# A change to a kernel

A Trainium2 kernel in raw Bass. Each change is traced through the code before it is run; then its result is given, and at the end why.

## The inputs

From the reference program:

~~~python
kernel_name = 'mk_gnn_preln_d2_gnn_r32_5f2463'
~~~

The reference program's inputs, by name, type and shape:

~~~text
x: float32 [3125, 128]
src: int32 [103125]
dst: int32 [103125]
edge_weight: float32 [103125]
L0_gnn_W_S_w: float32 [128, 128]
L0_gnn_W_S_b: float32 [128]
L0_gnn_W_N_w: float32 [128, 128]
L0_gnn_W_N_b: float32 [128]
L1_gnn_Wq: float32 [128, 128]
L1_gnn_bq: float32 [128]
L1_gnn_Wk: float32 [128, 128]
L1_gnn_bk: float32 [128]
L1_gnn_Wv: float32 [128, 128]
L1_gnn_bv: float32 [128]
L1_gnn_Ws: float32 [128, 128]
L1_gnn_bs: float32 [128]
~~~

## The kernel

This version passes the check below. Parts that the changes do not touch are left out, as marked.

~~~python
from contextlib import ExitStack
import numpy as np
import concourse.bass as bass
from concourse import mybir
ALU = mybir.AluOpType
ACT = mybir.ActivationFunctionType
AX = mybir.AxisListType.X
F32 = mybir.dt.float32
BF16 = mybir.dt.bfloat16
I32 = mybir.dt.int32
P = 128
N = 3125
D = 128
E = 103125
NT = -(-N // P)
NP = NT * P
# ... lines 17 to 27 left out
QN = 32
NQ = NP // (2 * QN)
NB = -(-NQ // 4)
NW = 2 * NB
WG = [(0, 4), (4, 6), (10, 6), (16, 6), (22, 4)]
KEYS = 2 * NT
GP = 8
NG = QN // GP
FIELDS = 5
F_KEY, F_LO, F_W = 0, 1, 2
assert sum(n for _, n in WG) == NW and all(n % 2 == 0 for _, n in WG)
# ... lines 39 to 51 stand in the diff
LOOP_FROM, LOOPS = 3, (NT - 4) // RING
LOOP_TO = LOOP_FROM + LOOPS * RING
STEPS = NT + 3
assert sum(n for _, n in SG) == NT and NSG % 2 == 0 and LOOP_TO < NT
TG = [(a, min(4, NT - a)) for a in range(0, NT, 4)]
FD = 640
NF = NP // FD
FH = FD // 2
def build_gnn(nc, x, dst, dst_next, dst_rows, samples, src, edge_weight, ids, consts, slow_iota,
              ws_t, wn_t, wq, wk, wv, wskip, b_s, b_n, bq, bk, bv, b_skip, out):
    outer = ExitStack()
    with outer:
        def sem(name):
            return outer.enter_context(nc.semaphore(name))
        def sb(stack, name, shape, dt=F32):
            return stack.enter_context(nc.sbuf_tensor(name, shape, dt))
        records = nc.dram_tensor("records", (EP + TAIL, REC), BF16).ap()
        gt = nc.dram_tensor("gt", (NT, P, NT, P), F32).ap()
        wt = nc.dram_tensor("wt", (NT, P, NT, P), F32).ap()
        bank = [outer.enter_context(nc.psum_tensor(f"bank{i}", [P, 2, 512], F32)) for i in range(4)]
        def ps(i):
# ... lines 73 to 79 stand in the diff
        bcol = sb(outer, "bcol", [P, 4])
        brow = sb(outer, "brow", [P, 3, D])
        ident = sb(outer, "ident", [P, P])
# ... lines 83 to 85 left out
        rstd = sb(outer, "rstd", [P, NT])
        flag = sb(outer, "flag", [1, 1], I32)
        eps_col = sb(outer, "eps_col", [P, 1])
        WS_, WN_, WQ_, WK_, WV_, WX_ = range(6)
        kt3 = kT[:].rearrange("p (t f) -> p t f", t=NT)
        hT3 = hT[:].rearrange("p (t f) -> p t f", t=NT)
        qt3 = qT[:].rearrange("p (t f) -> p t f", t=NT)
        stage_end = sem("stage_end")
        s_samp, s_dst, s_src, s_w, s_const, s_x, s_wts = (
            sem(n) for n in ("s_samp", "s_dst", "s_src", "s_w", "s_const", "s_x", "s_wts"))
# ... lines 96 to 113 left out
        s_init = sem("s_init")
        s_tab = sem("s_tab")
        s_var = sem("s_var")
        s_std = sem("s_std")
        s_xn = sem("s_xn")
        s_tp = sem("s_tp")
        s_hT = sem("s_hT")
        s_hn = sem("s_hn")
# ... lines 122 to 129 stand in the diff
        s1 = ExitStack()
        win_stack = ExitStack()
        xt = sb(win_stack, "xt", [P, FIELDS, NB * P], BF16)
        lo_tab = sb(win_stack, "lo_tab", [P, P, QN], BF16)
        key_tab = sb(win_stack, "key_tab", [P, KEYS, QN], BF16)
        ctab = sb(s1, "ctab", [P, 2 * P + KEYS])
# ... lines 136 to 165 left out
        s2 = ExitStack()
        oh_lo = sb(s2, "oh_lo", [P, 2, P, QN], BF16)
# ... lines 168 to 173 stand in the diff
        f_src = sb(s2f, "f_src", [P, EC])
# ... lines 175 to 181 left out
        s2f.close()
# ... lines 183 to 210 stand in the diff
        mbc = sb(s4, "mbc", [P, 2, P])
        rden = sb(s4, "rden", [P, 2, 1])
        pre = sb(s4, "pre", [P, 2, D])
# ... lines 214 to 220 stand in the diff
        sub_done, exp_done, p_done, num_ready, rd_ready, pre_ready = (
            sem(n) for n in ("sub_done", "exp_done", "p_done", "num_ready", "rd_ready", "pre_ready"))
        pos_ready, pos_step, elu_exp, out_ready = (sem(n) for n in ("pos_ready", "pos_step", "elu_exp", "out_ready"))
        out_st = [sem("out_st0"), sem("out_st1")]
# ... lines 225 to 230 left out
            return xin[:, :, f, :].rearrange("p b (s e) -> p b s e", s=2)
# ... lines 232 to 237 stand in the diff
            sp.dma_start(ctab[:], consts).then_inc(s_const, 16)
            sp.dma_start(nid[:], ids).then_inc(s_const, 16)
# ... lines 240 to 251 left out
            for i, b in enumerate((b_n, bv, b_skip)):
                sp.dma_start(brow[:, i, :], b.rearrange("(a f) -> a f", a=1).to_broadcast([P, D])).then_inc(s_wts, 16)
            sp.wait_ge(s_rec, 1)
# ... lines 255 to 268 stand in the diff
                sp.dma_start(f_w[:], edge_weight.rearrange("(p c) -> p c", p=P)).then_inc(fs_load, 16)
                sp.dma_start(f_dnum[:], slow_iota).then_inc(fs_load, 16)
                fq = FD // P
                with sp.Fori(0, NF) as c:
                    with sp.Fori(0, NT) as h:
                        sp.wait_ge(fs_ev, (c * NT + h) * 4 + 8)
                        for table, k in ((gt, 0), (wt, 1)):
                            sp.dma_start(
                                table[bass.ds(c * fq, fq), :, bass.ds(h, 1), :].rearrange("b p h n -> p (b h) n"),
# ... lines 278 to 310 stand in the diff
                    rows = min(P, N - t * P)
# ... lines 312 to 319 stand in the diff
                    store_rows(i * RING + k, k % 2)
            for t in range((NT - 5) // RING * RING, NT):
# ... lines 322 to 325 left out
        def _(pool):
            pool.memset(xs[:, NT - 1, :], 0.0).then_inc(s_x0, 1)
            pool.memset(ones[:], 1.0).then_inc(s_init, 1)
# ... lines 329 to 335 stand in the diff
                for k in range(a, a + n):
                    pool.indirect_dma_start(chunk[:, k, :], None, dst_rows,
                                            bass.IndirectOffsetOnAxis(first_i[:, k:k + 1], 0)).then_inc(s_chunk[g], 16)
# ... lines 339 to 346 left out
            end_stage(pool, 1)
# ... lines 348 to 360 stand in the diff
                for a, n in SG:
                    part = sm[:, v, a * P:(a + n) * P].rearrange("p (h d) -> p h d", d=P)
# ... lines 363 to 382 left out
            for t in range(LOOP_TO, STEPS):
                pool_step(t, t % RING, (t - 3) // 2)
        @block.scalar
# ... lines 386 to 392 stand in the diff
            for g, (a, n) in enumerate(WG):
                act.wait_ge(s_chunk[g], 16 * n)
                nc.scalar.copy(chunk_f[:, a:a + n, :], chunk[:, a:a + n, :]).then_inc(s_cast, 1)
# ... lines 396 to 404 left out
            for n, (a, k) in enumerate(TG):
                for t in range(a, a + k):
# ... lines 407 to 417 stand in the diff
                               ps(4 + b % 2).bitcast(BF16)[:, 0:FIELDS * P].rearrange("p (f n) -> p f n", f=FIELDS)
                               ).then_inc(s_xtev, 1)
# ... lines 420 to 425 stand in the diff
                with act.Fori(0, NF) as c:
                    with act.Fori(0, NT) as h:
                        act.wait_ge(fs_mm, c * NT + h + 1)
                        act.wait_ge(fs_free, c * NT + h + 1)
                        for a in range(2):
# ... lines 431 to 479 stand in the diff
                    w, s = (v - 1) % RING, t - 1
                    act.wait_ge(mb_ready, s + 1)
                    act.wait_ge(sub_done, s * NSG + NSG)
# ... lines 483 to 505 left out
        def _(dve):
            steps = [0]
            def step(ins):
                ins.then_inc(v_step, 1)
                steps[0] += 1
                dve.wait_ge(v_step, steps[0])
# ... lines 512 to 515 left out
            for g, (a, n) in enumerate(WG):
# ... lines 517 to 521 left out
                dve.wait_ge(v_step, steps[0])
# ... lines 523 to 529 stand in the diff
            dve.wait_ge(s_src, 16)
            step(V.tensor_scalar(t_i[:], src_i[:], P - 1, None, ALU.bitwise_and))
# ... lines 532 to 540 left out
            def layernorm(k):
                step(V.tensor_reduce(mean[:], xs[:], AX, ALU.add))
                step(V.tensor_scalar(mean[:], mean[:], 1.0 / D, None, ALU.mult))
                step(V.tensor_tensor(kt3, xs[:], mean[:].unsqueeze(2).to_broadcast([P, NT, D]), ALU.subtract))
                step(V.tensor_tensor(qt3, kt3, kt3, ALU.mult))
                V.tensor_reduce(rstd[:], qt3, AX, ALU.add).then_inc(s_var, 1)
                dve.wait_ge(s_std, k)
                step(V.reciprocal(mean[:], rstd[:]))
                V.tensor_tensor(kt3, kt3, mean[:].unsqueeze(2).to_broadcast([P, NT, D]), ALU.mult).then_inc(s_xn, 1)
# ... lines 550 to 564 left out
            dve.wait_ge(s_std, 1)
# ... lines 566 to 573 stand in the diff
                V.tensor_tensor(hv[:, a:a + k, 0:D], ps(2 + n % 2)[:, 0:k * D].rearrange("p (t f) -> p t f", f=D),
                                brow[:, 0:1, :].to_broadcast([P, k, D]), ALU.add).then_inc(s_hnev, 1)
# ... lines 576 to 587 left out
            V.tensor_reduce(badsum[:], bad[:], AX, ALU.add).then_inc(s_bad, 1)
            dve.wait_ge(s_badsum, 1)
            V.tensor_scalar(flag[:], ps(6)[0:1, 0:1], 1.0, None, ALU.min).then_inc(s_flag, 1)
# ... lines 591 to 596 stand in the diff
# ... lines 597 to 604 left out
                with dve.Fori(0, NF):
                    with dve.Fori(0, NT):
                        with dve.Fori(0, EC) as t:
# ... lines 608 to 612 left out
                            V.tensor_scalar(f_od[:, 1, :], f_dnum[:], f_dst[:, bass.ds(t, 1)], f_w[:, bass.ds(t, 1)],
                                            ALU.is_equal, ALU.mult).then_inc(fs_oh, 1)
# ... lines 615 to 654 stand in the diff
                dve.wait_ge(s_ready, t * NSG + g + 1)
                V.tensor_tensor(sm[:, v, a * P:(a + n) * P], score_bank(g)[:, 0:n * P],
# ... lines 657 to 710 left out
            for t in range(LOOP_TO, STEPS):
                dve_step(t, t % RING, t // RING)
# ... lines 713 to 725 stand in the diff
                if n >= 2:
                    pe.wait_ge(s_hT, n - 1)
                for j in range(k):
                    ins = T.transpose(ps(n % 2)[:, j * P:(j + 1) * P], kt3[:, a + j, :], ident[:])
                ins.then_inc(s_tp, 1)
            pe.wait_ge(s_wts, 16 * 12)
            for n, (a, k) in enumerate(TG):
# ... lines 733 to 735 left out
                for j in range(k):
# ... lines 737 to 742 stand in the diff
                    if b >= 2:
                        pe.wait_ge(s_xtev, b - 1)
                    for f in range(FIELDS):
# ... lines 746 to 756 stand in the diff
# ... lines 757 to 764 left out
                with pe.Fori(0, NF) as c:
                    with pe.Fori(0, NT) as h:
                        edge_column(True, c * NT + h)
# ... lines 768 to 842 stand in the diff
                pe.wait_ge(masked, t * NSG + g + 1)
                for j in range(n):
                    ins = T.matmul(score_bank(g)[:, j * P:(j + 1) * P], kT[:, (a + j) * P:(a + j + 1) * P],
                                   qT[:, bass.ds(t * P, P)], start=True, stop=True)
                ins.then_inc(s_ready, 1)
            def values(t, v, g):
                a, n = SG[g]
                pe.wait_ge(p_done, RING * NSG + t * NSG + g + 1)
# ... lines 851 to 857 stand in the diff
            def pe_step(t, v):
                now, before, two = live(t), live(t - 1), live(t - 2)
# ... lines 860 to 930 left out
~~~

## The check

Each version is built for the chip and then run in the instruction-level simulator with its race detector on. The run must end, and the outputs must be finite and agree with the reference within bounds. A version can fail by a data race, a semaphore race, a deadlock, NaN or inf, wrong values, a read of memory that it has not written, or a refusal by the build. The simulator fills memory that was never written with NaN and refuses most reads of bytes that still belong to an earlier tile. The race detector takes semaphore waits and drains, with what follows from them, as order. Queue order serves between TensorE's matmuls and transposes, except in the row-tile case below; on another engine it does not order a compute instruction's write after an earlier compute instruction's read, whatever the distance. It also counts as data races, when nothing orders them, two engines on one PSUM bank and 32-partition quadrant, reads included; two matmuls from different row tiles of one tiling mode into one bank and quadrant; and two Pool instructions in which different Q7 cores both read or both write the same 16 partitions, the cores being counted from each operand's start partition. A wait on an engine's compute instruction covers its earlier compute instructions. Most reads of SBUF or PSUM bytes last written under another tensor's name are refused, padding included.

## Change 1, to the kernel above

~~~diff
--- before.py
+++ after.py
@@ -39,13 +39,14 @@
 assert EC * P == EP and NQ % 2 == 0 and GP * KEYS <= 512 and 2 * SLOTS == P
 BIG = 2.0 ** 100
 SMALL = 2.0 ** 60
+PC = [(a, min(4, NT - a)) for a in range(0, NT, 4)]
+NPC = len(PC)
+SLOTS0 = 2 * NG
+assert NPC < SLOTS0 and NPC % 2 == 1 and NT % 2 == 1
 HC = 5
 NC = NT // HC
 CW = HC * P
-CA = 3 * P
-LB = 5
-NL = NT // LB
-assert NC * HC == NT and NL * LB == NT
+assert NC * HC == NT
 SG = [(0, 7), (7, 6), (13, 6), (19, 6)]
 NSG = len(SG)
 RING = 4
@@ -73,7 +74,7 @@
             return bank[i // 2][:, i % 2, :]
         xs = sb(outer, "xs", [P, NT, D])
         hT = sb(outer, "hT", [P, NP])
-        hv = sb(outer, "hv", [P, NT, D + 1])
+        hv = sb(outer, "hv", [P, NT, D])
         kT = sb(outer, "kT", [P, NP])
         qT = sb(outer, "qT", [P, NP])
         wts = sb(outer, "wts", [P, 6, D])
@@ -122,8 +123,6 @@
         s_hnev = sem("s_hnev")
         s_xt = sem("s_xt")
         s_xtev = sem("s_xtev")
-        s_skip = sem("s_skip")
-        s_skipev = sem("s_skipev")
         def end_stage(eng, k):
             eng.drain().then_inc(stage_end, 1)
             eng.wait_ge(stage_end, 5 * k)
@@ -168,6 +167,8 @@
         oh_key = sb(s2, "oh_key", [P, 2, 4, KEYS, QN], BF16)
         gst = sb(s2, "gst", [P, 2, NT, P])
         wst = sb(s2, "wst", [P, 2, NT, P])
+        wsb = sb(s2, "wsb", [P, 2, 4 * P])
+        hvb = sb(s2, "hvb", [P, 2, D])
         s2.close()
         s2f = ExitStack()
         f_dst = sb(s2f, "f_dst", [P, EC])
@@ -183,28 +184,29 @@
         win_stack.close()
         s_credit = sem("s_credit")
         onehot = sem("onehot")
-        part3 = sem("part3")
+        pool_part = sem("pool_part")
         groups = sem("groups")
         evacs = sem("evacs")
         st = [sem("st0"), sem("st1")]
         fs_load, fs_exp, fs_cvt, fs_num, fs_oh, fs_used, fs_mm, fs_ev, fs_st, fs_free = (
             sem(n) for n in ("fs_load", "fs_exp", "fs_cvt", "fs_num", "fs_oh", "fs_used", "fs_mm", "fs_ev", "fs_st", "fs_free"))
+        s34 = ExitStack()
+        vals = sb(s34, "vals", [P, NT, D + 1])
         s3 = ExitStack()
-        wload = sb(s3, "wload", [P, NL, LB, CW])
-        wsb = sb(s3, "wsb", [P, 5, CW])
+        xn = sb(s3, "xn", [P, 2, HC, D])
+        sq = sb(s3, "sq", [P, HC, D])
+        hc = sb(s3, "hc", [P, CW])
+        ln_c = sb(s3, "ln_c", [P, 3, HC])
         s3.close()
-        wl = [sem(f"wl{k}") for k in range(NL)]
-        turned = sem("turned")
-        wevac_a = sem("wevac_a")
-        wevac_v = sem("wevac_v")
-        l0_mm = sem("l0_mm")
-        agg_ready = sem("agg_ready")
-        agg_out = sem("agg_out")
-        s_r0, s_x1, s_kq, s_kqev, s_v, s_vev, s_qb = (
-            sem(n) for n in ("s_r0", "s_x1", "s_kq", "s_kqev", "s_v", "s_vev", "s_qb"))
+        s3.close()
+        turned, l0_ev, l0_mm, l0_add, hvb_ready, acc_mm, acc_ev = (
+            sem(n) for n in ("turned", "l0_ev", "l0_mm", "l0_add", "hvb_ready", "acc_mm", "acc_ev"))
+        fs_wl = [sem("fs_wl0"), sem("fs_wl1")]
+        r_turned, ln_step, sq_ready, ln_var, ln_std, ln_done, xn_turned, hc_ready = (
+            sem(n) for n in ("r_turned", "ln_step", "sq_ready", "ln_var", "ln_std", "ln_done", "xn_turned", "hc_ready"))
+        k_mm, q_mm, v_mm, skip_mm, proj_a, proj_v, s_qb = (
+            sem(n) for n in ("k_mm", "q_mm", "v_mm", "skip_mm", "proj_a", "proj_v", "s_qb"))
         s4 = ExitStack()
-        gl_sb = sb(s4, "gl_sb", [P, RING, NT * P])
-        sm = sb(s4, "sm", [P, RING, NT * P])
         mx = sb(s4, "mx", [P, P])
         mcol = sb(s4, "mcol", [P, 1])
         diag = sb(s4, "diag", [P, P])
@@ -214,7 +216,10 @@
         pos = sb(s4, "pos", [P, 2, D])
         neg = sb(s4, "neg", [P, 2, D])
         res = sb(s4, "res", [P, 2, D])
+        sm = sb(s4, "sm", [P, RING, NT * P])
+        gl_sb = sb(s4, "gl_sb", [P, RING, NT * P])
         s4.close()
+        s34.close()
         gl = [sem(f"gl{k}") for k in range(RING)]
         s_ready, masked, mx_ready, mt_ready, m_ready, dg_ready, mb_ready, mbc_ready = (
             sem(n) for n in ("s_ready", "masked", "mx_ready", "mt_ready", "m_ready", "dg_ready", "mb_ready", "mbc_ready"))
@@ -232,6 +237,8 @@
         def win_field(cell):
             return win4[:, :, 0:SLOTS, cell].rearrange("p (b s) e -> p b s e", s=2)
         chunk_f = chunk[:].bitcast(F32)
+        def pair(i):
+            return bank[i][:].rearrange("p a b -> p (a b)")
         @block.sync
         def _(sp):
             sp.dma_start(samp_i[:], samples.to_broadcast([P, NCH])).then_inc(s_samp, 16)
@@ -255,14 +262,19 @@
             sp.dma_start(records[0:EP, :].rearrange("(p c) f -> p c f", p=P), rec[:]).then_inc(s_recst, 16)
             sp.dma_start(records[EP:EP + TAIL, :], rpad[:].bitcast(BF16)).then_inc(s_recst, 16)
             sp.wait_ge(s_recst, 32)
-            for s, n in ((groups, 2 * NG), (evacs, 4), (turned, NT), (l0_mm, 5), (masked, 2),
-                         (wevac_a, 1), (wevac_v, 1), (agg_out, 2), (num_ready, RING), (mbc_ready, 1),
-                         (sub_done, 2 * NSG), (p_done, RING * NSG), (pre_ready, 2), (out_ready, 2),
-                         (out_st[0], 16), (out_st[1], 16), (fs_used, 1), (fs_ev, 4), (fs_free, 1)):
+            for s, n in ((groups, 2 * NG), (evacs, 4), (st[0], 16), (st[1], 16), (turned, NPC + 1), (l0_ev, 2),
+                         (l0_mm, 2), (l0_add, NPC + 2), (num_ready, RING), (mbc_ready, 1), (sub_done, 2 * NSG),
+                         (p_done, RING * NSG), (pre_ready, 2), (out_ready, 2), (out_st[0], 16), (out_st[1], 16),
+                         (fs_used, 1), (fs_ev, 4), (fs_free, 1)):
                 sp.sem_inc(s, n)
             sp.wait_ge(s_flag, 1)
             slow = sp.value_load(flag[0:1, 0:1], min_val=0, max_val=1)
             end_stage(sp, 1)
+            def load_w(t, v):
+                tile = sp.snap(t) if not isinstance(t, int) else t
+                sp.wait_ge(turned, NPC * t + 1)
+                sp.dma_start(wst[:, v, :, :].rearrange("p h n -> p (h n)"),
+                             wt[bass.ds(tile, 1), :, :, :].rearrange("b p h n -> (b p) (h n)")).then_inc(fs_wl[v], 16)
             with sp.If(slow):
                 sp.dma_start(f_i[:, 0, :], dst.rearrange("(p c) -> p c", p=P)).then_inc(fs_load, 16)
                 sp.dma_start(f_i[:, 1, :], src.rearrange("(p c) -> p c", p=P)).then_inc(fs_load, 16)
@@ -278,33 +290,30 @@
                                 f_g[:, k, :].rearrange("p (b n) -> p b n", n=P)).then_inc(fs_st, 16)
                         sp.wait_ge(fs_st, (c * NT + h) * 32 + 32)
                         sp.sem_inc(fs_free, 1)
+                with sp.Fori(0, NT // 2) as i:
+                    load_w(i * 2, 0)
+                    load_w(i * 2 + 1, 1)
+                load_w(NT - 1, 0)
             with sp.Else():
                 def store_tile(i, v):
                     tile = sp.snap(i * 2 + v)
                     sp.wait_ge(evacs, 4 + (i * 2 + v + 1) * (4 * NG))
-                    for table, buf in ((gt, gst), (wt, wst)):
-                        sp.dma_start(table[bass.ds(tile, 1), :, :, :].rearrange("b p h n -> (b p) (h n)"),
-                                     buf[:, v, :, :].rearrange("p h n -> p (h n)")).then_inc(st[v], 16)
+                    sp.dma_start(gt[bass.ds(tile, 1), :, :, :].rearrange("b p h n -> (b p) (h n)"),
+                                 gst[:, v, :, :].rearrange("p h n -> p (h n)")).then_inc(st[v], 16)
                 with sp.Fori(0, NT // 2) as i:
                     store_tile(i, 0)
                     store_tile(i, 1)
                 store_tile(NT // 2, 0)
-                sp.wait_ge(st[0], 32 * (NT // 2 + 1))
-                sp.wait_ge(st[1], 32 * (NT // 2))
+                sp.wait_ge(st[0], 16 + 16 * (NT // 2 + 1))
+                sp.wait_ge(st[1], 16 + 16 * (NT // 2))
             end_stage(sp, 2)
-            with sp.Fori(0, NC) as c:
-                first_tile = sp.snap(c * HC)
-                for k in range(NL):
-                    sp.wait_ge(turned, c * NT + LB * (k + 1))
-                    sp.dma_start(
-                        wload[:, k, :, :],
-                        wt[LB * k:LB * (k + 1), :, bass.ds(first_tile, HC), :].rearrange("b p h n -> p b (h n)"),
-                    ).then_inc(wl[k], 16)
-            end_stage(sp, 3)
             def load_g(t, v):
                 tile = t if isinstance(t, int) else sp.snap(t)
                 sp.wait_ge(p_done, (t + 1) * NSG)
                 sp.dma_start(gl_sb[:, v, :], gt[bass.ds(tile, 1), :, :, :].rearrange("b p h n -> (b p) (h n)")).then_inc(gl[v], 16)
+            for t in range(RING):
+                load_g(t, t)
+            end_stage(sp, 3)
             def store_rows(t, u):
                 sp.wait_ge(out_ready, 2 + t + 1)
                 if isinstance(t, int):
@@ -312,8 +321,7 @@
                     sp.dma_start(out[t * P:t * P + rows, :], res[0:rows, u, :]).then_inc(out_st[u], 16)
                 else:
                     sp.dma_start(out[bass.ds(sp.snap(t * P), P), :], res[:, u, :]).then_inc(out_st[u], 16)
-            for t in range(RING + 1):
-                load_g(t, t % RING)
+            load_g(RING, 0)
             with sp.Fori(0, (NT - 5) // RING) as i:
                 for k in range(RING):
                     load_g(i * RING + k + 5, (k + 5) % RING)
@@ -329,7 +337,6 @@
             pool.memset(rpad[:, 0:1], float(PAD_NODE)).then_inc(s_init, 1)
             pool.memset(rpad[:, 1:REC // 2], 0.0).then_inc(s_init, 1)
             pool.memset(rec32[:, :, 3], 0.0).then_inc(s_init, 1)
-            pool.memset(hv[:, :, D:D + 1], 1.0).then_inc(s_init, 1)
             pool.memset(eps_col[:], EPS).then_inc(s_init, 1)
             for g, (a, n) in enumerate(WG):
                 pool.wait_ge(s_idx, g + 1)
@@ -348,13 +355,18 @@
             with pool.If(slow):
                 pass
             with pool.Else():
-                with pool.Fori(0, NQ // 2) as i:
-                    for u in range(2):
-                        pool.wait_ge(onehot, (i * 2 + u) * 4 + 1)
-                        pool.tensor_tensor(oh_key[:, u, 3, :, :], oh_key[:, u, 0, :, :],
-                                           xt[:, F_W + 2:F_W + 3, bass.ds((i * 2 + u) * QN, QN)].to_broadcast([P, KEYS, QN]),
-                                           ALU.mult).then_inc(part3, 1)
+                def times(t, u, w):
+                    pool.tensor_tensor(oh_key[:, u, 1 + w, :, :], oh_key[:, u, 0, :, :],
+                                       xt[:, F_W + w:F_W + w + 1, bass.ds((t * 2 + u) * QN, QN)].to_broadcast([P, KEYS, QN]),
+                                       ALU.mult).then_inc(pool_part, 1)
+                with pool.Fori(0, NT) as t:
+                    pool.wait_ge(onehot, t * 7 + 1)
+                    times(t, 0, 2)
+                    pool.wait_ge(onehot, t * 7 + 5)
+                    times(t, 1, 2)
+                    times(t, 1, 1)
             end_stage(pool, 2)
+            pool.memset(vals[:, :, D:D + 1], 1.0)
             end_stage(pool, 3)
             def subtract_max(t, v):
                 pool.wait_ge(mbc_ready, 1 + t + 1)
@@ -386,7 +398,10 @@
         def _(act):
             act.wait_ge(s_w, 16)
             nc.scalar.activation(w_in[:], w_in[:], ACT.Exp, scale=-1.0).then_inc(s_ewx, 1)
-            act.wait_ge(s_init, 6)
+            act.wait_ge(s_const, 32)
+            nc.scalar.copy(lo_tab[:], ctab[:, 0:P].unsqueeze(2).to_broadcast([P, P, QN])).then_inc(s_tab, 1)
+            nc.scalar.copy(key_tab[:], ctab[:, 2 * P:2 * P + KEYS].unsqueeze(2).to_broadcast([P, KEYS, QN])).then_inc(s_tab, 1)
+            act.wait_ge(s_init, 5)
             act.wait_ge(s_x, 32)
             for t in range(NT):
                 nc.scalar.activation(kt3[:, t, :], xs[:, t, :], ACT.Identity, accum_out=nmean[:, t:t + 1]).then_inc(s_sum, 1)
@@ -407,11 +422,16 @@
                     ins = nc.scalar.activation(kt3[:, t, :], xs[:, t, :], ACT.Relu, bias=nmean[:, t:t + 1],
                                                scale=mean[:, t:t + 1])
                 ins.then_inc(s_xn, 1)
-            def relu_turned(first_count):
+            def copy_turned():
                 for n, (a, k) in enumerate(TG):
-                    act.wait_ge(s_tp, first_count + n + 1)
-                    nc.scalar.activation(hT[:, a * P:(a + k) * P], ps(n % 2)[:, 0:k * P], ACT.Relu).then_inc(s_hT, 1)
-            relu_turned(0)
+                    act.wait_ge(s_tp, n + 1)
+                    nc.scalar.copy(hT[:, a * P:(a + k) * P], ps(n % 2)[:, 0:k * P]).then_inc(s_hT, 1)
+            copy_turned()
+            act.wait_ge(s_wts, 16 * 12)
+            for j, (a, k) in enumerate(PC):
+                act.wait_ge(acc_mm, j + 1)
+                nc.scalar.activation(kT[:, a * P:(a + k) * P], ps(6 + j % 2)[:, 0:k * P], ACT.Identity,
+                                     bias=bcol[:, 0:1]).then_inc(acc_ev, 1)
             for b in range(NB):
                 act.wait_ge(s_xt, b + 1)
                 nc.scalar.copy(xt[:, :, b * P:(b + 1) * P],
@@ -420,6 +440,15 @@
             act.wait_ge(s_flag, 1)
             slow = act.value_load(flag[0:1, 0:1], min_val=0, max_val=1)
             end_stage(act, 1)
+            def act_hv(s, w):
+                act.wait_ge(l0_mm, NPC * s + 1)
+                nc.scalar.copy(hvb[:, w, :], hv[:, bass.ds(s, 1), :].rearrange("p t f -> p (t f)")).then_inc(hvb_ready, 1)
+            def act_piece(s, w, j):
+                n = PC[j][1] * P
+                at = (w + j) % 2
+                act.wait_ge(turned, NPC + 1 + NPC * s + j + 1)
+                act.wait_ge(l0_mm, NPC * s + j + 1)
+                nc.scalar.copy(wsb[:, at, 0:n], ps(4 + at)[:, 0:n]).then_inc(l0_ev, 1)
             with act.If(slow):
                 act.wait_ge(fs_load, 64)
                 nc.scalar.activation(f_w[:], f_w[:], ACT.Exp, scale=-1.0).then_inc(fs_exp, 1)
@@ -431,49 +460,66 @@
                             nc.scalar.activation(f_g[:, 0, a * FH:(a + 1) * FH], ps(a)[:, 0:FH], ACT.Identity,
                                                  bias=-SMALL, scale=BIG).then_inc(fs_ev, 1)
                             nc.scalar.copy(f_g[:, 1, a * FH:(a + 1) * FH], ps(2 + a)[:, 0:FH]).then_inc(fs_ev, 1)
+                def act_turn(s, w):
+                    act_hv(s, w)
+                    for j in range(NPC):
+                        act_piece(s, w, j)
+                with act.Fori(0, NT // 2) as i:
+                    act_turn(i * 2, 0)
+                    act_turn(i * 2 + 1, 1)
+                act_turn(NT - 1, 0)
             with act.Else():
-                def evacuate(i, v):
-                    if not (isinstance(i, int) and i == 0):
-                        act.wait_ge(st[v], i * 32)
-                    for u in range(2):
-                        for g in range(NG):
-                            act.wait_ge(groups, 2 * NG + ((i * 2 + v) * 2 + u) * NG + g + 1)
-                            def place(buf):
-                                half = buf[:, v, :, u * 2 * QN:(u + 1) * 2 * QN].rearrange("p h (s n) -> p n s h", s=2)
-                                return half[:, g * GP:(g + 1) * GP, :, :]
-                            def pairs(i):
-                                return ps(i)[:, 0:GP * KEYS].rearrange("p (j s h) -> p j s h", j=GP, s=2)
-                            nc.scalar.activation(place(gst), pairs(g % 2), ACT.Identity, bias=-SMALL,
-                                                 scale=BIG).then_inc(evacs, 1)
-                            nc.scalar.copy(place(wst), pairs(2 + g % 2)).then_inc(evacs, 1)
-                evacuate(0, 0)
-                evacuate(0, 1)
-                with act.Fori(1, NT // 2) as i:
-                    evacuate(i, 0)
-                    evacuate(i, 1)
-                evacuate(NT // 2, 0)
+                def evacuate(t, v, uses, j):
+                    u, g = j // NG, j % NG
+                    if j == 0:
+                        act.wait_ge(st[v], uses * 16 + 16)
+                        act.wait_ge(turned, NPC * t + 1)
+                    act.wait_ge(groups, 2 * NG + t * SLOTS0 + j + 1)
+                    def place(buf):
+                        half = buf[:, v, :, u * 2 * QN:(u + 1) * 2 * QN].rearrange("p h (s n) -> p n s h", s=2)
+                        return half[:, g * GP:(g + 1) * GP, :, :]
+                    def pairs(i):
+                        return ps(i)[:, 0:GP * KEYS].rearrange("p (j s h) -> p j s h", j=GP, s=2)
+                    nc.scalar.activation(place(gst), pairs(g % 2), ACT.Identity, bias=-SMALL, scale=BIG).then_inc(evacs, 1)
+                    nc.scalar.copy(place(wst), pairs(2 + g % 2)).then_inc(evacs, 1)
+                def act_tile(t, v, uses, before):
+                    for j in range(SLOTS0):
+                        evacuate(t, v, uses, j)
+                        if before and j == 0:
+                            act_hv(t - 1, 1 - v)
+                        if before and j < NPC:
+                            act_piece(t - 1, 1 - v, j)
+                act_tile(0, 0, 0, False)
+                with act.Fori(0, NT // 2) as i:
+                    act_tile(i * 2 + 1, 1, i, True)
+                    act_tile(i * 2 + 2, 0, i + 1, True)
+                act_hv(NT - 1, 0)
+                for j in range(NPC):
+                    act_piece(NT - 1, 0, j)
             end_stage(act, 2)
-            with act.Fori(0, NC) as c:
-                for b in range(NT):
-                    act.wait_ge(turned, NT + c * NT + b + 1)
-                    act.wait_ge(l0_mm, c * NT + b + 1)
-                    nc.scalar.copy(wsb[:, b % 5, CA:CW], ps(2 * (b % 2) + 1)[:, 0:CW - CA]).then_inc(wevac_a, 1)
-                act.wait_ge(agg_ready, c + 1)
-                nc.scalar.activation(kT[:, bass.ds(c * CW, CA)], ps(4)[:, 0:CA], ACT.Relu,
-                                     bias=bcol[:, 0:1]).then_inc(agg_out, 1)
-                nc.scalar.activation(kT[:, bass.ds(c * CW + CA, CW - CA)], ps(5)[:, 0:CW - CA], ACT.Relu,
-                                     bias=bcol[:, 0:1]).then_inc(agg_out, 1)
-            act.wait_ge(s_var, 1)
-            nc.scalar.activation(rstd[:], rstd[:], ACT.Sqrt, bias=eps_col[:, 0:1], scale=1.0 / D).then_inc(s_std, 1)
-            relu_turned(len(TG))
+            def act_square(d):
+                act.wait_ge(ln_step, d * 4 + 4)
+                nc.scalar.activation(sq[:], xn[:, d % 2, :, :], ACT.Square).then_inc(sq_ready, 1)
+            def act_root(d):
+                act.wait_ge(ln_var, d + 1)
+                nc.scalar.activation(ln_c[:, 1, :], ln_c[:, 1, :], ACT.Sqrt, bias=eps_col[:, 0:1],
+                                     scale=1.0 / D).then_inc(ln_std, 1)
+            act_square(0)
+            act_root(0)
             act.wait_ge(s_qb, 1)
-            for n, (a, k) in enumerate(TG):
-                act.wait_ge(s_kq, 2 * n + 1)
-                nc.scalar.activation(kT[:, a * P:(a + k) * P], ps(2)[:, 0:k * P], ACT.Identity,
-                                     bias=bcol[:, 2:3]).then_inc(s_kqev, 1)
-                act.wait_ge(s_kq, 2 * n + 2)
-                nc.scalar.activation(qT[:, a * P:(a + k) * P], ps(3)[:, 0:k * P], ACT.Identity,
-                                     bias=bcol[:, 3:4], scale=float(D) ** -0.5).then_inc(s_kqev, 1)
+            for d in range(NC):
+                cols = slice(d * CW, (d + 1) * CW)
+                act.wait_ge(xn_turned, d + 1)
+                nc.scalar.activation(hc[:], pair(1)[:, 0:CW], ACT.Relu).then_inc(hc_ready, 1)
+                if d + 1 < NC:
+                    act_square(d + 1)
+                act.wait_ge(k_mm, d + 1)
+                nc.scalar.activation(kT[:, cols], pair(2)[:, 0:CW], ACT.Identity, bias=bcol[:, 2:3]).then_inc(proj_a, 1)
+                if d + 1 < NC:
+                    act_root(d + 1)
+                act.wait_ge(q_mm, d + 1)
+                nc.scalar.activation(qT[:, cols], pair(2)[:, 0:CW], ACT.Identity, bias=bcol[:, 3:4],
+                                     scale=float(D) ** -0.5).then_inc(proj_a, 1)
             end_stage(act, 3)
             def act_step(t, v):
                 if live(t - 1):
@@ -523,7 +569,7 @@
                 step(V.tensor_scalar(first[:, a:a + n], cnt[:, a:a + n], -1.0, 0.0, ALU.add, ALU.max))
                 V.tensor_copy(first_i[:, a:a + n], first[:, a:a + n]).then_inc(s_idx, 1)
             dve.wait_ge(s_dst, 32)
-            dve.wait_ge(s_init, 6)
+            dve.wait_ge(s_init, 5)
             step(V.tensor_copy(rec32[:, :, 0], dst_i[:]))
             step(V.tensor_tensor(t_f[:], dstn_i[:], dst_i[:], ALU.is_lt))
             step(V.tensor_reduce(bad[:, 0:1], t_f[:], AX, ALU.add))
@@ -566,8 +612,6 @@
             V.reciprocal(mean[:], rstd[:]).then_inc(s_ln, 1)
             dve.wait_ge(s_ln, 2)
             V.tensor_tensor(nmean[:], nmean[:], mean[:], ALU.mult).then_inc(s_ln, 1)
-            V.tensor_copy(lo_tab[:], ctab[:, 0:P].unsqueeze(2).to_broadcast([P, P, QN])).then_inc(s_tab, 1)
-            V.tensor_copy(key_tab[:], ctab[:, 2 * P:2 * P + KEYS].unsqueeze(2).to_broadcast([P, KEYS, QN])).then_inc(s_tab, 1)
             dve.wait_ge(s_wts, 16 * 12)
             for n, (a, k) in enumerate(TG):
                 dve.wait_ge(s_hn, n + 1)
@@ -591,6 +635,13 @@
             dve.wait_ge(s_flag, 1)
             slow = dve.value_load(flag[0:1, 0:1], min_val=0, max_val=1)
             end_stage(dve, 1)
+            def dve_piece(s, w, j):
+                a, n = PC[j]
+                at = (w + j) % 2
+                dve.wait_ge(l0_mm, 2 + NPC * s + j + 1)
+                dve.wait_ge(l0_add, NPC * s + j + 3)
+                cols = slice(a * P, (a + n) * P)
+                V.tensor_tensor(kT[:, cols], kT[:, cols], ps(6 + at)[:, 0:n * P], ALU.add).then_inc(l0_add, 1)
             with dve.If(slow):
                 dve.wait_ge(fs_load, 64)
                 V.tensor_copy(f_dst[:], f_i[:, 0, :]).then_inc(fs_cvt, 1)
@@ -615,40 +666,86 @@
                         next_numbers(f_snum, P)
                     next_numbers(f_snum, -NP)
                     next_numbers(f_dnum, FD)
+                with dve.Fori(0, NT // 2) as i:
+                    for w in range(2):
+                        for j in range(NPC):
+                            dve_piece(i * 2 + w, w, j)
+                for j in range(NPC):
+                    dve_piece(NT - 1, 0, j)
             with dve.Else():
-                with dve.Fori(0, NQ // 2) as i:
-                    for u in range(2):
-                        q = i * 2 + u
-                        dve.wait_ge(groups, (q + 1) * NG)
-                        def along(f, n):
-                            return xt[:, f:f + 1, bass.ds(q * QN, QN)].to_broadcast([P, n, QN])
-                        V.tensor_tensor(oh_key[:, u, 0, :, :], along(F_KEY, KEYS), key_tab[:], ALU.is_equal).then_inc(onehot, 1)
-                        V.tensor_tensor(oh_lo[:, u, :, :], along(F_LO, P), lo_tab[:], ALU.is_equal).then_inc(onehot, 1)
-                        dve.wait_ge(onehot, q * 4 + 1)
-                        for w in range(2):
-                            V.tensor_tensor(oh_key[:, u, 1 + w, :, :], oh_key[:, u, 0, :, :], along(F_W + w, KEYS),
-                                            ALU.mult).then_inc(onehot, 1)
+                def quad(t, u, pieces):
+                    q = t * 2 + u
+                    dve.wait_ge(groups, (q + 1) * NG)
+                    def along(f, n):
+                        return xt[:, f:f + 1, bass.ds(q * QN, QN)].to_broadcast([P, n, QN])
+                    V.tensor_tensor(oh_key[:, u, 0, :, :], along(F_KEY, KEYS), key_tab[:], ALU.is_equal).then_inc(onehot, 1)
+                    V.tensor_tensor(oh_lo[:, u, :, :], along(F_LO, P), lo_tab[:], ALU.is_equal).then_inc(onehot, 1)
+                    if pieces:
+                        dve_piece(*pieces[0])
+                    dve.wait_ge(onehot, t * 7 + u * 4 + 1)
+                    for w in range(2 - u):
+                        V.tensor_tensor(oh_key[:, u, 1 + w, :, :], oh_key[:, u, 0, :, :], along(F_W + w, KEYS),
+                                        ALU.mult).then_inc(onehot, 1)
+                    for piece in pieces[1:]:
+                        dve_piece(*piece)
+                def dve_tile(t, v, before, two_before):
+                    quad(t, 0, [(t - 2, v, j) for j in range(3, NPC)] if two_before else [])
+                    quad(t, 1, [(t - 1, 1 - v, j) for j in range(3)] if before else [])
+                dve.wait_ge(s_tab, 2)
+                dve_tile(0, 0, False, False)
+                dve_tile(1, 1, True, False)
+                with dve.Fori(1, NT // 2) as i:
+                    dve_tile(i * 2, 0, True, True)
+                    dve_tile(i * 2 + 1, 1, True, True)
+                dve_tile(NT - 1, 0, True, True)
+                for j in range(3, NPC):
+                    dve_piece(NT - 2, 1, j)
+                for j in range(NPC):
+                    dve_piece(NT - 1, 0, j)
             end_stage(dve, 2)
-            with dve.Fori(0, NC) as c:
-                for b in range(NT):
-                    dve.wait_ge(turned, NT + c * NT + b + 1)
-                    dve.wait_ge(l0_mm, c * NT + b + 1)
-                    V.tensor_copy(wsb[:, b % 5, 0:CA], ps(2 * (b % 2))[:, 0:CA]).then_inc(wevac_v, 1)
-            for n, (a, k) in enumerate(TG):
-                dve.wait_ge(s_r0, n + 1)
-                V.tensor_tensor(xs[:, a:a + k, :], xs[:, a:a + k, :],
-                                ps(6 + n % 2)[:, 0:k * D].rearrange("p (t f) -> p t f", f=D), ALU.add).then_inc(s_x1, 1)
-            dve.wait_ge(s_x1, len(TG))
-            step(V.tensor_scalar(bcol[:, 3:4], bcol[:, 1:2], float(D) ** -0.5, None, ALU.mult))
-            layernorm(2)
+            mean_c, var_c, inv_c = (ln_c[:, r, :] for r in range(3))
+            def tiles(d):
+                return slice(d * HC, (d + 1) * HC)
+            def along_row(col):
+                return col.unsqueeze(2).to_broadcast([P, HC, D])
+            def rows_in(i):
+                return pair(i)[:, 0:CW].rearrange("p (t f) -> p t f", f=D)
+            def centre(d):
+                flat = xs[:, tiles(d), :].rearrange("p t f -> p (t f)")
+                dve.wait_ge(r_turned, d + 1)
+                V.scalar_tensor_tensor(out=flat, in0=pair(0)[:, 0:CW], scalar=0.0, in1=flat, op0=ALU.max,
+                                       op1=ALU.add).then_inc(ln_step, 1)
+                dve.wait_ge(ln_step, d * 4 + 1)
+                V.tensor_reduce(mean_c, xs[:, tiles(d), :], AX, ALU.add).then_inc(ln_step, 1)
+                dve.wait_ge(ln_step, d * 4 + 2)
+                V.tensor_scalar(mean_c, mean_c, 1.0 / D, None, ALU.mult).then_inc(ln_step, 1)
+                dve.wait_ge(ln_step, d * 4 + 3)
+                V.tensor_tensor(xn[:, d % 2, :, :], xs[:, tiles(d), :], along_row(mean_c), ALU.subtract).then_inc(ln_step, 1)
+            def variance(d):
+                dve.wait_ge(sq_ready, d + 1)
+                V.tensor_reduce(var_c, sq[:], AX, ALU.add).then_inc(ln_var, 1)
+            def normalise(d):
+                dve.wait_ge(ln_std, d + 1)
+                V.reciprocal(inv_c, var_c).then_inc(ln_done, 1)
+                dve.wait_ge(ln_done, d * 2 + 1)
+                V.tensor_tensor(xn[:, d % 2, :, :], xn[:, d % 2, :, :], along_row(inv_c), ALU.mult).then_inc(ln_done, 1)
             V.tensor_scalar(bcol[:, 3:4], bcol[:, 1:2], float(D) ** -0.5, None, ALU.mult).then_inc(s_qb, 1)
-            for n, (a, k) in enumerate(TG):
-                dve.wait_ge(s_v, n + 1)
-                V.tensor_tensor(hv[:, a:a + k, 0:D], ps(4 + n % 2)[:, 0:k * D].rearrange("p (t f) -> p t f", f=D),
-                                brow[:, 1:2, :].to_broadcast([P, k, D]), ALU.add).then_inc(s_vev, 1)
-                dve.wait_ge(s_skip, n + 1)
-                V.tensor_tensor(hT3[:, a:a + k, :], ps(6 + n % 2)[:, 0:k * D].rearrange("p (t f) -> p t f", f=D),
-                                brow[:, 2:3, :].to_broadcast([P, k, D]), ALU.add).then_inc(s_skipev, 1)
+            centre(0)
+            variance(0)
+            normalise(0)
+            for d in range(NC):
+                if d + 1 < NC:
+                    centre(d + 1)
+                dve.wait_ge(v_mm, d + 1)
+                V.tensor_tensor(vals[:, tiles(d), 0:D], rows_in(3), brow[:, 1:2, :].to_broadcast([P, HC, D]),
+                                ALU.add).then_inc(proj_v, 1)
+                if d + 1 < NC:
+                    variance(d + 1)
+                dve.wait_ge(skip_mm, d + 1)
+                V.tensor_tensor(hT3[:, tiles(d), :], rows_in(3), brow[:, 2:3, :].to_broadcast([P, HC, D]),
+                                ALU.add).then_inc(proj_v, 1)
+                if d + 1 < NC:
+                    normalise(d + 1)
             end_stage(dve, 3)
             def mask(t, v, g):
                 a, n = SG[g]
@@ -713,13 +810,6 @@
         @block.tensor
         def _(pe):
             T = nc.tensor
-            def turn_rows(first_count, src3, done, banks, free):
-                for n, (a, k) in enumerate(TG):
-                    if n >= 2:
-                        pe.wait_ge(free, first_count + n - 1)
-                    for j in range(k):
-                        ins = T.transpose(ps(banks + n % 2)[:, j * P:(j + 1) * P], src3[:, a + j, :], ident[:])
-                    ins.then_inc(done, 1)
             pe.wait_ge(s_id, 2)
             for n, (a, k) in enumerate(TG):
                 pe.wait_ge(s_xn, n + 1)
@@ -737,6 +827,11 @@
                     ins = T.matmul(ps(2 + n % 2)[:, j * D:(j + 1) * D], hT[:, (a + j) * P:(a + j + 1) * P], wts[:, WN_, :],
                                    start=True, stop=True)
                 ins.then_inc(s_hn, 1)
+            for j, (a, k) in enumerate(PC):
+                if j >= 2:
+                    pe.wait_ge(acc_ev, j - 1)
+                T.matmul(ps(6 + j % 2)[:, 0:k * P], wts[:, WS_, :], hT[:, a * P:(a + k) * P], start=True,
+                         stop=True).then_inc(acc_mm, 1)
             for g, (a, n) in enumerate(WG):
                 pe.wait_ge(s_xin, (g + 1) * FIELDS)
                 for b in range(a // 2, (a + n) // 2):
@@ -746,11 +841,27 @@
                         ins = T.transpose(ps(4 + b % 2).bitcast(BF16)[:, f * P:(f + 1) * P], xin[:, b, f, :], ident_b[:])
                     ins.then_inc(s_xt, 1)
             pe.wait_ge(s_bad, 1)
-            pe.wait_ge(s_init, 6)
+            pe.wait_ge(acc_ev, NPC)
+            pe.wait_ge(s_init, 5)
             T.matmul(ps(6)[0:1, 0:1], badsum[:], ones[:, 0:1], start=True, stop=True).then_inc(s_badsum, 1)
             pe.wait_ge(s_flag, 1)
             slow = pe.value_load(flag[0:1, 0:1], min_val=0, max_val=1)
             end_stage(pe, 1)
+            def pe_turn(s, w, j):
+                a, n = PC[j]
+                at = (w + j) % 2
+                pe.wait_ge(l0_ev, NPC * s + j + 1)
+                for h in range(n):
+                    ins = T.transpose(ps(4 + at)[:, h * P:(h + 1) * P], wst[:, w, a + h, :], ident[:])
+                ins.then_inc(turned, 1)
+            def pe_product(s, w, j):
+                n = PC[j][1] * P
+                at = (w + j) % 2
+                if j == 0:
+                    pe.wait_ge(hvb_ready, s + 1)
+                pe.wait_ge(l0_ev, 2 + NPC * s + j + 1)
+                pe.wait_ge(l0_add, NPC + NPC * s + j + 1)
+                T.matmul(ps(6 + at)[:, 0:n], hvb[:, w, :], wsb[:, at, 0:n], start=True, stop=True).then_inc(l0_mm, 1)
             with pe.If(slow):
                 def edge_column(first, tiles_before=None):
                     pe.wait_ge(fs_oh, 3)
@@ -768,75 +879,85 @@
                         with pe.Fori(1, EC):
                             edge_column(False)
                         pe.drain().then_inc(fs_mm, 1)
+                def pe_tile_slow(s, w, uses):
+                    pe.wait_ge(fs_wl[w], uses * 16 + 16)
+                    for j in range(NPC + 1):
+                        if j < NPC:
+                            pe_turn(s, w, j)
+                        if j >= 1:
+                            pe_product(s, w, j - 1)
+                with pe.Fori(0, NT // 2) as i:
+                    pe_tile_slow(i * 2, 0, i)
+                    pe_tile_slow(i * 2 + 1, 1, i)
+                pe_tile_slow(NT - 1, 0, NT // 2)
             with pe.Else():
-                with pe.Fori(0, NQ // 2) as i:
-                    for u in range(2):
-                        q = i * 2 + u
-                        pe.wait_ge(onehot, q * 4 + 4)
-                        pe.wait_ge(part3, q + 1)
-                        for g in range(NG):
-                            pe.wait_ge(evacs, (q * NG + g) * 2 + 2)
-                            for j in range(GP):
-                                p = g * GP + j
-                                lo = oh_lo[:, u, :, p]
-                                for w in range(3):
-                                    T.matmul(ps(2 + g % 2)[:, j * KEYS:(j + 1) * KEYS], lo, oh_key[:, u, 1 + w, :, p],
-                                             start=w == 0, stop=w == 2)
-                                ins = T.matmul(ps(g % 2)[:, j * KEYS:(j + 1) * KEYS], lo, oh_key[:, u, 0, :, p],
-                                               start=True, stop=True)
-                            ins.then_inc(groups, 1)
+                def pe_group(t, j):
+                    u, g = j // NG, j % NG
+                    if g == 0:
+                        pe.wait_ge(onehot, t * 7 + 4 + 3 * u)
+                        pe.wait_ge(pool_part, t * 3 + 1 + 2 * u)
+                    pe.wait_ge(evacs, (t * SLOTS0 + j) * 2 + 2)
+                    for n in range(GP):
+                        p = g * GP + n
+                        lo = oh_lo[:, u, :, p]
+                        for w in range(3):
+                            T.matmul(ps(2 + g % 2)[:, n * KEYS:(n + 1) * KEYS], lo, oh_key[:, u, 1 + w, :, p],
+                                     start=w == 0, stop=w == 2)
+                        ins = T.matmul(ps(g % 2)[:, n * KEYS:(n + 1) * KEYS], lo, oh_key[:, u, 0, :, p],
+                                       start=True, stop=True)
+                    ins.then_inc(groups, 1)
+                def pe_layer0(s, w, j):
+                    if j == 0:
+                        pe.wait_ge(evacs, 4 + (s + 1) * 2 * SLOTS0)
+                    if j < NPC:
+                        pe_turn(s, w, j)
+                    if j >= 1:
+                        pe_product(s, w, j - 1)
+                def pe_tile(t, v, before):
+                    for j in range(SLOTS0):
+                        pe_group(t, j)
+                        if before:
+                            pe_layer0(t - 1, 1 - v, j)
+                pe_tile(0, 0, False)
+                with pe.Fori(0, NT // 2) as i:
+                    pe_tile(i * 2 + 1, 1, True)
+                    pe_tile(i * 2 + 2, 0, True)
+                for j in range(SLOTS0):
+                    pe_layer0(NT - 1, 0, j)
             end_stage(pe, 2)
-            with pe.Fori(0, NC) as c:
-                def turn(b):
-                    k = b // LB
-                    if b % LB == 0:
-                        pe.wait_ge(wl[k], c * 16 + 16)
-                    for s in (wevac_a, wevac_v):
-                        pe.wait_ge(s, c * NT + max(b, 1))
-                    for h in range(HC):
-                        to = ps(2 * (b % 2))[:, h * P:(h + 1) * P] if h < 3 else ps(2 * (b % 2) + 1)[:, (h - 3) * P:(h - 2) * P]
-                        ins = T.transpose(to, wload[:, k, b % LB, h * P:(h + 1) * P], ident[:])
-                    ins.then_inc(turned, 1)
-                def product(b):
-                    for s in (wevac_a, wevac_v):
-                        pe.wait_ge(s, 1 + c * NT + b + 1)
-                    T.matmul(ps(4)[:, 0:CA], hv[:, b, 0:D], wsb[:, b % 5, 0:CA], start=b == 0, stop=False)
-                    T.matmul(ps(5)[:, 0:CW - CA], hv[:, b, 0:D], wsb[:, b % 5, CA:CW], start=b == 0,
-                             stop=False).then_inc(l0_mm, 1)
-                turn(0)
-                for b in range(NT):
-                    if b + 1 < NT:
-                        turn(b + 1)
-                    if b == 0:
-                        pe.wait_ge(agg_out, c * 2 + 2)
-                    product(b)
-                T.matmul(ps(4)[:, 0:CA], wts[:, WS_, :], hT[:, bass.ds(c * CW, CA)], start=False, stop=True)
-                T.matmul(ps(5)[:, 0:CW - CA], wts[:, WS_, :], hT[:, bass.ds(c * CW + CA, CW - CA)], start=False,
-                         stop=True).then_inc(agg_ready, 1)
-            pe.wait_ge(agg_out, 2 + 2 * NC)
-            turn_rows(0, kt3, s_r0, 6, s_x1)
-            pe.wait_ge(s_xn, len(TG) + 1)
-            turn_rows(len(TG), kt3, s_tp, 0, s_hT)
-            pe.wait_ge(s_hT, 2 * len(TG))
-            for n, (a, k) in enumerate(TG):
-                if n >= 1:
-                    pe.wait_ge(s_kqev, 2 * n - 1)
-                T.matmul(ps(2)[:, 0:k * P], wts[:, WK_, :], hT[:, a * P:(a + k) * P], start=True, stop=True).then_inc(s_kq, 1)
-                if n >= 1:
-                    pe.wait_ge(s_kqev, 2 * n)
-                T.matmul(ps(3)[:, 0:k * P], wts[:, WQ_, :], hT[:, a * P:(a + k) * P], start=True, stop=True).then_inc(s_kq, 1)
-                if n >= 2:
-                    pe.wait_ge(s_vev, n - 1)
-                for j in range(k):
-                    ins = T.matmul(ps(4 + n % 2)[:, j * D:(j + 1) * D], hT[:, (a + j) * P:(a + j + 1) * P], wts[:, WV_, :],
-                                   start=True, stop=True)
-                ins.then_inc(s_v, 1)
-                if n >= 2:
-                    pe.wait_ge(s_skipev, n - 1)
-                for j in range(k):
-                    ins = T.matmul(ps(6 + n % 2)[:, j * D:(j + 1) * D], hT[:, (a + j) * P:(a + j + 1) * P], wts[:, WX_, :],
-                                   start=True, stop=True)
-                ins.then_inc(s_skip, 1)
+            def turn_sums(d):
+                if d >= 1:
+                    pe.wait_ge(ln_step, d * 4 - 3)
+                for j in range(HC):
+                    a = (d * HC + j) * P
+                    ins = T.transpose(pair(0)[:, j * P:(j + 1) * P], kT[:, a:a + P], ident[:])
+                ins.then_inc(r_turned, 1)
+            def across(i, w, done):
+                for a, n in ((0, 4 * P), (4 * P, CW - 4 * P)):
+                    ins = T.matmul(pair(i)[:, a:a + n], wts[:, w, :], hc[:, a:a + n], start=True, stop=True)
+                ins.then_inc(done, 1)
+            def down(i, w, done):
+                for j in range(HC):
+                    ins = T.matmul(pair(i)[:, j * D:(j + 1) * D], hc[:, j * P:(j + 1) * P], wts[:, w, :], start=True, stop=True)
+                ins.then_inc(done, 1)
+            turn_sums(0)
+            for d in range(NC):
+                if d + 1 < NC:
+                    turn_sums(d + 1)
+                pe.wait_ge(ln_done, d * 2 + 2)
+                for j in range(HC):
+                    ins = T.transpose(pair(1)[:, j * P:(j + 1) * P], xn[:, d % 2, j, :], ident[:])
+                ins.then_inc(xn_turned, 1)
+                pe.wait_ge(hc_ready, d + 1)
+                if d >= 1:
+                    pe.wait_ge(proj_a, d * 2)
+                    pe.wait_ge(proj_v, d * 2)
+                across(2, WK_, k_mm)
+                down(3, WV_, v_mm)
+                pe.wait_ge(proj_a, d * 2 + 1)
+                across(2, WQ_, q_mm)
+                pe.wait_ge(proj_v, d * 2 + 1)
+                down(3, WX_, skip_mm)
             end_stage(pe, 3)
             def scores(t, g):
                 a, n = SG[g]
@@ -851,7 +972,7 @@
                 if g == 0:
                     pe.wait_ge(pre_ready, t + 1)
                 for h in range(a, a + n):
-                    ins = T.matmul(ps(4 + v % 2)[:, 0:D + 1], sm[:, v, h * P:(h + 1) * P], hv[:, h, :], start=h == 0,
+                    ins = T.matmul(ps(4 + v % 2)[:, 0:D + 1], sm[:, v, h * P:(h + 1) * P], vals[:, h, :], start=h == 0,
                                    stop=h == NT - 1)
                 if g == NSG - 1:
                     ins.then_inc(num_ready, 1)
~~~

### Trace

1. Hunks in order.
- Constants: PC, NPC=7, SLOTS0=8; CA, LB and NL go. NT=25, NC=5, CW=640.
- `hv` loses its ones column. Semaphores s_skip and s_skipev go.
- s2 gains wsb and hvb. New s34 holds `vals`; s3 becomes xn, sq, hc, ln_c; s4 ends with sm, gl_sb.
- New semaphores l0_ev, l0_add, hvb_ready, acc_mm, acc_ev and the ln and projection sets; turned and l0_mm are declared again.
- `pair(i)` views two banks as 1024 columns.
- SP: new initial increments, load_w (slow branch), gst stores only, four load_g calls before end of stage 3.
- Pool: one s_init memset fewer; `times`; memset of the vals column.
- Act: tables, kT seed, evacuation mixed with layer 0, chunked layer norm.
- DVE: quads with dve_piece, then chunked stage 3. PE: the matching work. Stage 4 reads vals.

2. Is there space? Stage 2: xt 16640, lo_tab 8192, key_tab 3200, oh_lo 16384, oh_key 25600, gst 25600, wst 25600, wsb 4096, hvb 1024 make 126336 bytes. Outer is about 70 KB, five 12800-byte tensors among it. Near 196 KB against about 212,800. Stage 4 has 102400 for sm and gl_sb, 12900 for vals and under 10 KB of small tiles, so less. A second `s3.close()` on an empty ExitStack does nothing.

3. Do early gl_sb loads overwrite live stage 3 tiles? s3 takes 5120+2560+2560+60 = 10300 bytes after vals. In s4, gl_sb comes after sm (51200), so it starts well past them. `p_done` begins at RING*NSG=16 and t=3 waits 16. The gt stores were waited through st (16+16·13 and 16+16·12). Clear.

4. s_init: ones, two rpad, rec32, eps make 5, and the printed waits ask 5. Waits in left-out lines cannot be judged. s_tab still reaches 2; act waits s_const 32 before reading ctab, and DVE waits s_tab 2 before using the tables.

5. The kT seed. kt3 shares kT's bytes; can act overwrite it while PE transposes? `copy_turned` has waited s_tp for all seven groups, so no. Piece j uses ps(6+j%2); PE waits acc_ev j-1, meaning piece j-2 is out. The badsum matmul on ps(6) waits acc_ev 7. s_wts 192 covers bcol. Replacing Relu by copy is harmless, since kt3 was already Relu'd by act.

6. One-hot counts. Per tile: quad 0 gives onehot 4, quad 1 gives 3. PE waits 7t+4 and 7t+7; Pool waits 7t+1 and 7t+5; pool_part grows by 3, PE waits 3t+1 and 3t+3. Slots for u=1: DVE writes 0 and 1, Pool writes 3 and 2. For u=0, DVE writes 0,1,2, Pool writes 3. Reuse: DVE waits groups (q+1)·4 with initial 8, so quad q-2 is finished on PE, and PE had waited for Pool. No slot is written by two engines.

7. Layer 0 counts, with n=7s+j. turned starts at 8, l0_ev 2, l0_mm 2, l0_add 9.
- pe_turn waits l0_ev n+1: pieces through n-2 evacuated, ps(4+at) free. The parity (w+j)%2 equals n%2 because 7 is odd.
- act_piece waits turned 8+n+1 and l0_mm n+1: wsb of n-2 has been consumed.
- pe_product waits l0_ev 3+n and l0_add n+8: add n-2 done, ps(6+at) free.
- dve_piece waits l0_mm n+3 (product n) and l0_add n+3 (add n-7, the previous write to the same kT columns).
Every producer and reuse is covered, for n=0, 7 and 174 alike.

8. wst and hvb reuse. evacuate at j=0 waits turned 7t+1, which is 8+7(t-1): tiles through t-2 turned. PE waits evacs 4+16(s+1) before reading tile s. act_hv(s) waits l0_mm 7s+1, meaning products through (s-1, 5), beyond the tile s-2 products that used hvb[w]. gst waits st[v] 16+16·uses: t=2 uses 1, t=24 uses 12. These hold.

9. Can this cycle for ever? Take PE tile t with layer0(t-1). Of the quads, groups (t,0..3) need only quad 0. DVE in quad (t,1) waits product (t-1,0), which PE issues in slot 1, before group (t,4) needs onehot 7t+7. Pieces 1 and 2 need products in slots 2 and 3. Product (t-1,5) in slot 6 needs add 3, done in DVE tile t+1 quad 0, whose groups wait is met by group (t,3), and whose piece 3 needs product 3 in slot 4. Act's hv(t-1) needs product (t-2,5), in the preceding PE tile. Act piece j needs turn j, issued just after group (t,j). The tail issues adds (23,3..6), from layer0(23) in PE's last tile, and (24,0..6), matching PE's last layer0(24). No cycle appears.

10. Values: the old code summed hv[b] times transposed wt[b,:,h,:] into output tile h, plus WS·hT and bias, then Relu. The new code adds the same products into kT, seeded with WS·hT+bias, and applies max 0 in `centre`. The same sum in another order.

11. Stage 3 hazards on DVE, where queue order does not order a write after a read.
- mean_c: centre(d+1) waits ln_step 4(d+1)+1, covering the former subtract.
- var_c: written after ln_done 2d+1 was waited. inv_c: the former multiply is covered because PE waited ln_done 2d+2 before v_mm and skip_mm, which DVE waits.
- xn[(d+1)%2]: r_turned d+2 follows PE's transposes of d-1; the square was seen through sq_ready.
- sq: act waits ln_step 4(d+1)+4, after variance(d).
The Trainium skill warns that DVE's own pipeline flush does not make read-after-write safe; each such pair here has its wait.

12. PSUM in stage 3: pair(0) PE/DVE through ln_step 4d-3; pair(1) through hc_ready; pair(2) through proj_a 2d and 2d+1; pair(3) through proj_v likewise. Each matmul stays in one bank: columns 0-511 and 512-639, or 128-wide slices, as the skill's PSUM page demands. hc is rewritten only after xn_turned d+2, behind PE's last read. kT columns d are overwritten after k_mm, behind turn_sums(d). Act's root(d+1) waits ln_var d+2, which needs v_mm d+1, issued before PE's wait on proj_a: no cycle.

13. vals: the ones column comes from Pool after stage 2, the rest from DVE for all 25 tiles, before end_stage 3. scalar_tensor_tensor takes one PSUM input, which is legal. In the slow branch, wst starts 67584 bytes into s2; the f_ tiles' total is partly in left-out lines and this cannot be completed.

14. No fault was found. The riskiest new access is DVE's accumulation into kT from ps(6+at), closed by `dve.wait_ge(l0_add, NPC * s + j + 3)` with PE's l0_add wait. What remains is unseen waits and build limits. The forecast is a pass.

Verdict before the run: it passes the check (chance of passing: 83 in 100).

### Result

The version deadlocked.

~~~text
DeadlockException: Deadlock detected!
simulate(): machine quiescent with 53 timeline(s) still parked — deadlock:
  core 0 I-1446: parked on SemWait { wait: SyncWait { sync_type: semaphore, id: 196, ant_name: Some("mb_ready"), wait_mode: sem_ge_imm, wait_value: Some(1), wait_reg: None }, receive_overhead_ns: 4 }
  core 0 I-241: parked on SemWait { wait: SyncWait { sync_type: semaphore, id: 200, ant_name: Some("p_done"), wait_mode: sem_ge_imm, wait_value: Some(20), wait_reg: None }, receive_overhead_ns: 0 }
  core 0 I-2504: parked on SemWait { wait: SyncWait { sync_type: semaphore, id: 190, ant_name: Some("s_ready"), wait_mode: sem_ge_imm, wait_value: Some(1), wait_reg: None }, receive_overhead_ns: 7 }
  core 0 I-4728: parked on SemWait { wait: SyncWait { sync_type: semaphore, id: 191, ant_name: Some("masked"), wait_mode: sem_ge_imm, wait_value: Some(1), wait_reg: None }, receive_overhead_ns: 29 }
[cut]
~~~

## Trying a fix

The message has I-4728 parked on `masked` for 1, I-2504 on `s_ready` for 1, I-1446 on `mb_ready` for 1 and I-241 on `p_done` for 20; its list is cut. In `scores`, PE waits `masked` for t * NSG + g + 1, which is 1 at the first group, before the matmuls that raise `s_ready`. DVE waits `s_ready` for 1 before it masks, which likely is what raises `masked`. `load_g(RING, 0)` needs `p_done` 20 against a seed of 16, so it waits downstream. The old SP list seeded `(masked, 2)`; the rewritten list drops it, although stage 4 still counts from it. A repair has to supply those two credits. Restoring the seed keeps both score groups in flight, whereas lowering the wait would alter every later count. No other semaphore still counted from a seed lost its entry.

~~~diff
--- before.py
+++ after.py
@@ -264,5 +264,5 @@
             sp.wait_ge(s_recst, 32)
             for s, n in ((groups, 2 * NG), (evacs, 4), (st[0], 16), (st[1], 16), (turned, NPC + 1), (l0_ev, 2),
-                         (l0_mm, 2), (l0_add, NPC + 2), (num_ready, RING), (mbc_ready, 1), (sub_done, 2 * NSG),
+                         (l0_mm, 2), (l0_add, NPC + 2), (masked, 2), (num_ready, RING), (mbc_ready, 1), (sub_done, 2 * NSG),
                          (p_done, RING * NSG), (pre_ready, 2), (out_ready, 2), (out_st[0], 16), (out_st[1], 16),
                          (fs_used, 1), (fs_ev, 4), (fs_free, 1)):
~~~

With `masked` at 2 before stage 1 ends, the first two score groups start at once and the third waits for the first mask, as in the version that passed. The seed adds no space and touches no other count. The remaining risk is a fault in stage 4 that the deadlock hid, such as the moved `gl_sb` and `sm` or the new `vals`, or wrong values at the end. Those were counted as sound, so a pass is likely. Chance of passing: 90 in 100.

The patched version passed the check.

The run confirms that the one missing seed was what kept the kernel from ending, and that no second fault lay behind it for the check; the patched version was not run on a chip. The patch cures the fault and gives up nothing of the change: it restores the starting count that stage 4 had before. That the mask raises `masked` remains a reading of left-out lines, which the try marked as likely.

## Why change 1 failed

The deciding rule comes from the code: a loop of two engines in which each waits for the other before it gives its own signal needs a starting credit on one side, or first waits there that are skipped (as PE's `if j >= 2` does for `acc_ev`) or lowered. PE's `scores` waits `masked` before its matmuls, and DVE's mask waits `s_ready` before it reads `score_bank(g)`. Before the change, `(masked, 2)` in SP's list let PE fill two score groups ahead of any mask. A chip would hang too: the Trainium skill's page "Debugging Trainium Hangs" names unsatisfiable semaphore waits as a cause of hangs. The failing version on a chip was not run.

The trace in hindsight. Step 1 recorded this hunk only as "SP: new initial increments" and listed none of the dropped entries. Step 7 then recounted the starting values of `turned`, `l0_ev`, `l0_mm` and `l0_add`, the semaphores that pace layer 0 in the new code. No step compared the removed list with the new one.

Step 9 asked "Can this cycle for ever?" but followed only stage 2, and step 12 ruled out a cycle in stage 3. Of stage 4's starting values the trace checked only `p_done`, in step 3. Step 14 therefore found no fault, and its sentence that only unseen waits and build limits remained was false: the wait on `masked` is printed, and so is the list that lost its entry.

The printed code was enough to raise the doubt, though the line raising `masked` is left out: the entry vanishes from the list, while the waits in `scores` and in the mask, both printed in the kernel, are not touched by the diff. The entries `wevac_a`, `wevac_v` and `agg_out` also vanish, but their semaphores go with them. The counts in steps 2, 6, 7 and 8 stand on recount, and the patched version passed without touching any of them.

To carry over. When a change rewrites a list of preset semaphore credits, compare it entry by entry with the old list, and for each entry that disappears look for waits on that semaphore that remain, including in stages the change barely touches.
